# A change to a kernel

A Trainium2 kernel in raw Bass. Each change is traced through the code before it is run; then its result is given, and at the end why.

## The inputs

From the reference program:

~~~python
kernel_name = 'mk_decoder_preln_d4_seqx_r4_55d34e'
~~~

The reference program's inputs, by name, type and shape:

~~~text
x: float32 [8, 100, 256]
ctx_1024: float32 [8, 361, 256]
ctxb_2048x8: float32 [8, 361, 8]
mask_Bx1x1xS2_if1: int32 [8, 1, 1, 361]
mask_BxSxS2_bk0: bool [8, 100, 361]
L0_attn_w_q: float32 [16, 64, 256]
L0_attn_w_k: float32 [16, 64, 256]
L0_attn_w_v: float32 [16, 64, 256]
L0_attn_w_o: float32 [1024, 256]
L0_xattn_Wq: float32 [256, 256]
L0_xattn_bq: float32 [256]
L0_xattn_Wk: float32 [256, 256]
L0_xattn_bk: float32 [256]
L0_xattn_Wv: float32 [256, 256]
L0_xattn_bv: float32 [256]
L0_xattn_Wo: float32 [256, 256]
L0_xattn_bo: float32 [256]
L0_ffn_Ws1: float32 [256, 128]
L0_ffn_Ws2: float32 [128, 256]
L0_ffn_W1: float32 [8, 256, 128]
L0_ffn_W2: float32 [8, 128, 256]
L0_ffn_Wr: float32 [256, 8]
L1_attn_Wq: float32 [256, 256]
L1_attn_bq: float32 [256]
L1_attn_Wk: float32 [256, 256]
L1_attn_bk: float32 [256]
L1_attn_Wv: float32 [256, 256]
L1_attn_bv: float32 [256]
L1_attn_Wo: float32 [256, 256]
L1_attn_bo: float32 [256]
L1_xattn_Wq: float32 [256, 256]
L1_xattn_bq: float32 [256]
L1_xattn_Wk: float32 [256, 256]
L1_xattn_bk: float32 [256]
L1_xattn_Wv: float32 [256, 256]
L1_xattn_bv: float32 [256]
L1_xattn_Wo: float32 [256, 256]
L1_xattn_bo: float32 [256]
L1_ffn_gate_w: float32 [256, 8]
L1_ffn_gate_b: float32 [8]
L1_ffn_w1: float32 [8, 256, 1024]
L1_ffn_b1: float32 [8, 1024]
L1_ffn_w2: float32 [8, 1024, 256]
L1_ffn_b2: float32 [8, 256]
L1_ffn_ws1: float32 [256, 1024]
L1_ffn_bs1: float32 [1024]
L1_ffn_ws2: float32 [1024, 256]
L1_ffn_bs2: float32 [256]
L2_attn_delta: float32 [256, 2, 1]
L2_attn_alpha: float32 [256, 2, 1]
L2_attn_beta: float32 [256, 2, 1]
L2_attn_gamma: float32 [256, 2]
L2_attn_omega: float32 [256]
L2_xattn_Wq: float32 [256, 256]
L2_xattn_Wkv: float32 [512, 256]
L2_xattn_Wout: float32 [256, 256]
L2_ffn_Wr: float32 [8, 256]
L2_ffn_W1: float32 [8, 256, 1024]
L2_ffn_W2: float32 [8, 1024, 256]
L3_attn_q_c: float32 [64, 256]
L3_attn_beta: float32 [16]
L3_attn_Wq: float32 [256, 256]
L3_attn_bq: float32 [256]
L3_attn_Wk: float32 [256, 256]
L3_attn_bk: float32 [256]
L3_attn_Wv: float32 [256, 256]
L3_attn_bv: float32 [256]
L3_attn_Wo: float32 [256, 256]
L3_attn_bo: float32 [256]
L3_xattn_Wq: float32 [256, 256]
L3_xattn_Wk: float32 [256, 256]
L3_xattn_Wv: float32 [256, 256]
L3_xattn_Wo: float32 [256, 256]
L3_xattn_bo: float32 [256]
L3_ffn_Wg: float32 [256, 256]
L3_ffn_bg: float32 [256]
L3_ffn_We: float32 [8, 256, 256]
L3_ffn_be: float32 [8, 256]
~~~

## The kernel

This version passes the check below. Parts that the changes do not touch are left out, as marked.

~~~python
from contextlib import ExitStack
import numpy as np
import concourse.bass as bass
from concourse import mybir
B, S, E = 8, 100, 256
P = 128
KC = E // P
SKV = 361
CH = 121
NCH = 3
PADKV = CH * NCH
LAST = SKV - CH * (NCH - 1)
EPS = 1e-5
NEG = -1e30
NE = 8
# ... lines 16 to 27 left out
        self.ident = ctx.enter_context(nc.sbuf_tensor("ident", [P, P], F32))
        self.stats = ctx.enter_context(nc.sbuf_tensor("stats", [S, B, 6], F32))
        self.moments = ctx.enter_context(nc.sbuf_tensor("moments", [S, B, 2], F32))
        self.std = ctx.enter_context(nc.sbuf_tensor("std", [S, B, 1], F32))
        self.rstd = ctx.enter_context(nc.sbuf_tensor("rstd", [S, B, 1], F32))
        self.wide = ctx.enter_context(nc.psum_tensor("wide", [P, 4, 512], F32))
        self.turned = ctx.enter_context(nc.psum_tensor("turned", [P, 2, 512], F32))
        self.summed = ctx.enter_context(nc.psum_tensor("summed", [P, 2, 512], F32))
        self.tiles = None
# ... lines 37 to 71 left out
    for _ in range(count):
# ... lines 73 to 84 left out
    def load(self, sp, net, which=(0, 1, 2)):
# ... lines 86 to 89 left out
        for (b0, _), loaded in zip(self.parts, self.loaded):
            if b0 == b:
                engine.wait_ge(loaded, 16)
class RowTiles:
    def __init__(self, net, ctx, name):
        self.kt = ctx.enter_context(net.nc.sbuf_tensor(name + "_kt", [P, 2, B, KC, PADKV], F32))
        self.q4 = ctx.enter_context(net.nc.sbuf_tensor(name + "_q4", [P, 2, B, KC, S], F32))
class Ahead:
    KEYS = [("k", b, m) for b in range(B) for m in range(KC)]
    V_PARTS = ((0, 2), (2, NCH))
    def __init__(self, net, ctx):
        self.net = net
        self.kt = ctx.enter_context(net.nc.sbuf_tensor("ahead_kt", [P, B, KC, SKV], F32))
# ... lines 103 to 105 left out
    def values(self, b0, b1):
        return [("v", b, i) for b in range(b0, b1) for i in range(2)]
# ... lines 108 to 111 left out
    def project(self, pe, what, u):
# ... lines 113 to 118 left out
        for c in range(*self.V_PARTS[i]):
            at = (c - self.V_PARTS[i][0]) * E
# ... lines 121 to 136 left out
class Soon:
    KEYS = [(b, m) for b in range(B) for m in range(KC)]
    V_PARTS = ((0, 2), (2, NCH))
    SLOTS = 4
    WIDTH = 16 * 17 + 32 - 17
    QUERIES = ((0, 4), (4, 7), (7, B))
    def __init__(self, net, ctx):
        def sb(name, shape):
            return ctx.enter_context(net.nc.sbuf_tensor("soon_" + name, shape, F32))
        self.net = net
        self.wk, self.wv = sb("wk", [P, KC, E]), sb("wv", [P, KC, E])
        self.bk, self.bv = sb("bk", [P, KC]), sb("bv", [P, E])
        self.energy, self.gates = sb("energy", [CH, B * NCH, 8]), sb("gates", [CH, B * NCH])
        self.kd = sb("kd", [P, self.SLOTS, KC, PADKV])
        self.v1 = sb("v1", [CH, B, NCH, self.WIDTH])
        self.late_qt = sb("late_qt", [P, B // 2, KC, S])
        self.keys_loaded, self.values_loaded, self.energy_loaded = (net.nc.alloc_semaphore(name=f"soon_{n}_loaded") for n in ("keys", "values", "energy"))
        self.kt_spread = [net.nc.alloc_semaphore(name=f"soon_kt{n}_spread") for n in range(B // 2)]
        self.q_spread = [net.nc.alloc_semaphore(name=f"soon_q{n}_spread") for n in range(len(self.QUERIES))]
    def load(self, sp):
        dram = self.net.dram
# ... lines 158 to 175 left out
def l0_attn(net):
    nc, dram = net.nc, net.dram
    H, D = 16, 64
    HD = H * D
    MC = HD // P
    PAIRS = B // 2
    OCTETS = 2 * B
    PS = 2 * S
    J = MC // 2
    HALF = HD // 2
    order = [("xt", 0, 0)]
    order += [(w, 0, i) for w in "qk" for i in (0, 1)]
    early, late = {}, {}
    for o in range(OCTETS):
        pair, at = divmod(o, 4)
# ... lines 191 to 210 left out
    with ExitStack() as ctx:
        def sb(name, shape, dt=F32):
            return ctx.enter_context(nc.sbuf_tensor("l0a_" + name, shape, dt))
# ... lines 214 to 218 left out
        qt, kt = sb("qt", [P, 2, MC, PS]), sb("kt", [P, 2, MC, PS])
# ... lines 220 to 225 left out
        yt = sb("yt", [P, 2, MC, S])
        sem = {n: net.sem("l0a_" + n) for n in (
            "x0_loaded", "x1_loaded", "ident_loaded", "qk0_loaded", "qk1_loaded", "causal_loaded", "wv_loaded", "wo_loaded",
            "var_ready", "std_ready", "xn_ready", "unit_psum", "unit0_free", "unit1_free", "unit2_free",
            "s_psum", "s_taken", "s_ready", "e_ready", "p_ready", "pt_psum", "pt_ready", "y_psum", "y_ready")}
        unit_free = [sem[f"unit{i}_free"] for i in range(RING)]
        scored, turned, weighed = net.wide[0:S, 0:2, 0:J * S], net.turned[0:S, :, 0:J * S], net.summed[:, 1, 0:J * S]
        ring = (net.wide[:, 2, :], net.wide[:, 3, :], net.summed[:, 0, :])
# ... lines 234 to 241 left out
                sp.dma_start(net.ident[:], dram["ident"]).then_inc(sem["ident_loaded"], 16)
# ... lines 243 to 288 left out
                                pe.wait_ge(sem["y_ready"], 2 * n + m // J + 1)
# ... lines 290 to 321 left out
                        pe.wait_ge(sem["y_ready"], o)
# ... lines 323 to 327 left out
                                last.then_inc(sem["y_psum"], 1)
# ... lines 329 to 342 left out
                pe.wait_ge(sem["y_ready"], OCTETS - 1)
# ... lines 344 to 369 left out
                    act.wait_ge(sem["y_psum"], 2 * o + 2)
                    act.activation(yt[:, o // 2 % 2, o % 2 * J:(o % 2 + 1) * J, :], weighed.rearrange("p (j s) -> p j s", j=J),
                                   ACT.Copy).then_inc(sem["y_ready"], 1)
# ... lines 373 to 413 left out
                def divide(o):
                    dve.wait_ge(sem["e_ready"], o + 1)
                    dve.tensor_reduce(rs[:], pr[:, o % 2], X_AX, ALU.add)
                    dve.drain()
                    dve.reciprocal(rs[:], rs[:])
                    dve.drain()
                    dve.tensor_tensor(pr[:, o % 2], pr[:, o % 2], rs[:].unsqueeze(3).broadcast_to([S, 2, J, S]), ALU.mult).then_inc(sem["p_ready"], 1)
                def normal(pair):
                    if pair >= 2:
                        wait_written(dve, ("xt", pair - 2, 0))
                    for a in range(2):
                        last = normalise(dve, net, xn[:, pair % 2, a, :], 2 * pair + a)
                    last.then_inc(sem["xn_ready"], 1)
                def moments(b0, b1):
                    for b in range(b0, b1):
                        dve.bn_stats(net.stats[:, b, :], net.x[:, b, :])
                    dve.drain()
                    for b in range(b0, b1):
                        dve.bn_aggr(net.moments[:, b, :], net.stats[:, b, :])
                    dve.drain()
                    dve.tensor_scalar(net.std[:, b0:b1], net.moments[:, b0:b1, 1:2], EPS, None, ALU.add).then_inc(sem["var_ready"], 1)
# ... lines 435 to 438 left out
                def add(b):
                    what = ("out", b, b // (B - 1))
                    wait_written(dve, what)
                    dve.tensor_tensor(net.x[:, b, :], net.x[:, b, :], ring[unit[what] % RING][0:S, 0:E], ALU.add).then_inc(unit_free[unit[what] % RING], 1)
# ... lines 443 to 462 left out
def cross_attn16(net, name, rope=False, biases=False, key_mask=False, fresh=False, spread=False):
    nc, dram = net.nc, net.dram
    H, D, V, Q = 16, 16, 32, 4
# ... lines 466 to 468 left out
    SCALE = D ** -0.5
    R = 32
# ... lines 471 to 473 left out
    LOW = 400
    HALF = B // 2
# ... lines 476 to 478 left out
    kt, q4 = net.tiles.kt, net.tiles.q4
    with ExitStack() as ctx:
        def sb(n, shape, dt=F32):
            return ctx.enter_context(nc.sbuf_tensor(name + "_" + n, shape, dt))
# ... lines 483 to 486 left out
        qt = both[:, B * KC * S:2 * B * KC * S].rearrange("p (b k s) -> p b k s", k=KC, b=B)
        sums = both[:].rearrange("p (b g s) -> p b g s", b=B, g=NQ)
        if rope:
            bq = sb("bq", [P, KC])
# ... lines 491 to 510 left out
        yt = sb("yt", [P, 2, KC, S])
        delta = sb("delta", [S, 2, E])
        sem = {n: net.sem(name + "_" + n) for n in (
            "wk_loaded", "wv_loaded", "wq_loaded", "wo_loaded", "rope_loaded", "words_loaded", "row_loaded",
            "var_ready", "std_ready", "ones_ready", "q4_clear", "kt_clear", "mask_ready", "mask_stored", "valid_ready",
            "unit_psum", "unit0_free", "unit1_free", "unit2_free", "unit3_free", "xn_ready", "xt_ready", "some_ready", "moved", "keys_rotated", "q_rotated", "q_scaled",
            "v_psum", "v_ready", "k_ready", "q_ready", "kt0_spread", "kt1_spread", "kt2_spread", "q0_spread", "q1_spread",
            "kt0_pool", "kt1_pool", "kt2_pool", "q0_pool", "q1_pool", "mask_spread",
# ... lines 519 to 522 left out
        q_spread = [sem[f"q{i}_spread"] for i in range(2)]
# ... lines 524 to 527 left out
        wide = net.wide
# ... lines 529 to 531 left out
        order = []
# ... lines 533 to 558 left out
        with nc.Block() as block:
            @block.sync
            def _(sp):
# ... lines 562 to 575 left out
                if key_mask:
# ... lines 577 to 579 left out
                    for jj in range(2):
                        sp.dma_start(kt[W::R, jj], dram_mask.partition_broadcast(Q)).then_inc(sem["mask_spread"], 16)
                def spread_queries(half):
                    if fresh and half == 0:
                        sp.wait_ge(sem["q4_clear"], 1)
                    sp.wait_ge(sem["q_ready"], KC * (half + 1))
                    for j in range(0, P // D, 1 if fresh else 2):
                        to = R * (j % Q) + 1
                        sp.dma_start(q4[to:to + D, j // Q, half * HALF:(half + 1) * HALF], qt[j * D:(j + 1) * D, half * HALF:(half + 1) * HALF]).then_inc(q_spread[half], 16)
                def spread_keys(group):
                    b0, b1 = GROUPS[group]
                    if fresh:
                        sp.wait_ge(sem["kt_clear"], b1 // 2)
                    else:
                        sp.wait_ge(sem["kt_clear"], 1)
                        sp.wait_ge(sem["k_ready"], KC * b1)
# ... lines 596 to 601 stand in the diff
                    spread_keys(1)
                    spread_queries(1)
                    spread_keys(2)
            @block.tensor
            def _(pe):
                if not spread:
                    keep_busy(pe, net, 18 if fresh else 12)
                def project(what):
# ... lines 610 to 631 left out
                def values(b):
                    if b >= 2:
                        pe.wait_ge(v_free, b - 1)
                    for c in range(NCH):
                        bank = v_bank[c // 2][0:rows_of(c), b % 2, (c % 2) * E:(c % 2 + 1) * E]
                        for k in range(KC):
                            last = pe.matmul(bank, ctxt[:, b, k, c * CH:c * CH + rows_of(c)], wv[:, k, :], start=k == 0, stop=k == KC - 1)
                    last.then_inc(sem["v_psum"], 1)
# ... lines 640 to 675 left out
                def weigh(n):
# ... lines 677 to 686 left out
                def back(b):
                    pe.wait_ge(sem["sums_ready"], NQ * (b + 1))
                    if b >= 2:
                        pe.wait_ge(sem["y_ready"], b - 1)
                    for g in range(NQ):
                        last = pe.transpose(wide[0:S, b % 2, g * P:(g + 1) * P], sums[:, b, g, :], net.ident[:])
                    last.then_inc(sem["back_psum"], 1)
                def turn_y(b):
                    pe.wait_ge(sem["y_ready"], b + 1)
                    if b >= 2:
                        pe.wait_ge(sem["yt_ready"], b - 1)
                    for k in range(KC):
                        last = pe.transpose(wide[:, 2 + b % 2, k * S:(k + 1) * S], y[:, b % 2].rearrange("s h d -> s (h d)")[:, k * P:(k + 1) * P], net.ident[0:S, 0:S])
                    last.then_inc(sem["yt_psum"], 1)
# ... lines 701 to 703 left out
                    pe.wait_ge(sem["yt_ready"], b + 1)
# ... lines 705 to 728 left out
                                pe.wait_ge(sem["wq_loaded"], 32 if biases else 16)
# ... lines 730 to 734 left out
                    pe.wait_ge(sem["wq_loaded"], 32 if biases else 16)
# ... lines 736 to 796 left out
                def values(b):
                    act.wait_ge(sem["v_psum"], b + 1)
                    for c in range(NCH):
                        last = act.activation(values_of(b, c), values_psum(b, c), ACT.Copy)
                    last.then_inc(sem["v_ready"], 1)
# ... lines 802 to 810 left out
                    act.drain().then_inc(sem["q_ready"], KC)
# ... lines 812 to 842 left out
                    last.then_inc(sem["yt_ready"], 1)
                def take(n):
                    act.wait_ge(sem["w_psum"], n + 1)
                    act.activation(sums[:, n // NQ, n % NQ, :], scored[0][:, LOW:LOW + S], ACT.Copy).then_inc(sem["sums_ready"], 1)
# ... lines 847 to 893 left out
                    pool.wait_ge(sem["q_ready"], KC * (half + 1))
# ... lines 895 to 968 left out
                        dve.wait_ge(sem["wq_loaded"], 32)
                dve.wait_ge(sem["ones_ready"], 1)
                def values(b):
                    dve.wait_ge(sem["v_psum"], b + 1)
                    for c in range(NCH):
                        last = dve.tensor_copy(values_of(b, c), values_psum(b, c))
                    last.then_inc(v_free, 1)
# ... lines 976 to 984 left out
                    dve.drain().then_inc(sem["q_ready"], 1)
# ... lines 986 to 1023 left out
                def divide(b):
                    if b >= 2:
                        dve.wait_ge(sem["yt_psum"], b - 1)
                    dve.tensor_tensor(y[:, b % 2], got(b)[:, :, 0:D], rs[:, b % 2].unsqueeze(2).broadcast_to([S, H, D]), ALU.mult).then_inc(sem["y_ready"], 1)
# ... lines 1028 to 1030 left out
                def add(b):
                    if bo is not None:
                        dve.tensor_tensor(net.x[:, b, :], net.x[:, b, :], delta[:, b % 2], ALU.add)
                    else:
                        dve.wait_ge(sem["out_psum"], b + 1)
                        dve.tensor_tensor(net.x[:, b, :], net.x[:, b, :], net.turned[0:S, b % 2, 0:E], ALU.add).then_inc(sem["out_done"], 1)
# ... lines 1037 to 1060 left out
    D = 64
    SCALE = D ** -0.5
    HALF = B // 2
# ... lines 1064 to 1066 left out
    order = [("x", a, 0) for a in range(HALF)] + [("q", half, m) for half in range(2) for m in range(KC)]
# ... lines 1068 to 1072 left out
        def sb(n, shape, dt=F32):
            return ctx.enter_context(nc.sbuf_tensor("l2x_" + n, shape, dt))
# ... lines 1075 to 1078 left out
        xt, qt = sb("xt", [P, KC, B, S]), sb("qt", [P, KC, B, S])
# ... lines 1080 to 1084 left out
        yt = sb("yt", [P, 2, KC, S])
        sem = {n: net.sem("l2x_" + n) for n in (
            "wq_loaded", "wo_loaded", "words_loaded", "var_ready", "std_ready", "cleared", "xn_ready",
            "unit_psum", "unit0_free", "unit1_free", "unit2_free", "unit3_free", "s_psum", "m_ready", "e_ready", "p_ready", "t_psum", "pt_ready",
            "y_psum", "yt_ready", "out_psum", "out_done")}
        unit_free = [sem[f"unit{i}_free"] for i in range(RING)]
        ring = (net.wide[:, 2, :], net.wide[:, 3, :], net.summed[:, 0, :], net.summed[:, 1, :])
        turned = net.turned[0:CH, :, 0:NCH * S]
# ... lines 1093 to 1152 left out
                    last.then_inc(sem["y_psum"], 1)
                def add(b):
                    if b == 0:
                        pe.wait_ge(sem["wo_loaded"], 16)
                    pe.wait_ge(sem["yt_ready"], b + 1)
                    for k in range(KC):
                        last = pe.matmul(added(b), yt[:, b % 2, k, :], wo[:, k, :], start=k == 0, stop=k == KC - 1)
                    last.then_inc(sem["out_psum"], 1)
                for a in range(HALF):
                    project(("x", a, 0))
                pe.wait_ge(sem["wq_loaded"], 16)
# ... lines 1164 to 1204 left out
                        act.wait_ge(sem["y_psum"], u - 1)
                    act.activation(pt[:, u % 2].rearrange("k r c s -> k r (c s)"), turned, ACT.Copy).then_inc(sem["pt_ready"], 1)
                def copy_yt(b):
                    act.wait_ge(sem["y_psum"], 2 * b + 2)
                    if b >= 2:
                        act.wait_ge(sem["out_psum"], b - 1)
                    act.activation(yt[:, b % 2].rearrange("p k s -> p (k s)"), weighed(b), ACT.Copy).then_inc(sem["yt_ready"], 1)
# ... lines 1212 to 1244 left out
                def divide(u):
                    dve.wait_ge(sem["e_ready"], u + 1)
                    dve.reciprocal(rs[:, u % 2], rs[:, u % 2])
                    dve.drain()
                    for r in range(2):
                        last = dve.tensor_scalar(pr[:, u % 2, r, 0:SKV], pr[:, u % 2, r, 0:SKV], rs[:, u % 2, r:r + 1], None, ALU.mult)
                    last.then_inc(sem["p_ready"], 1)
                def add(b):
                    dve.wait_ge(sem["out_psum"], b + 1)
                    dve.tensor_tensor(net.x[:, b, :], net.x[:, b, :], added(b), ALU.add).then_inc(sem["out_done"], 1)
# ... lines 1255 to 1269 left out
def top_two_vector(dve, net, t, gap_ready, exp_ready, both=None, both_ready=None):
# ... lines 1271 to 1307 left out
    SLOTS = 3
    YB = 4
    HALF = B * S // 2
    HALF_B = B // 2
    with ExitStack() as ctx:
        def sb(n, shape, dt=F32):
            return ctx.enter_context(nc.sbuf_tensor("l0f_" + n, shape, dt))
        w1 = sb("w1", [P, SLOTS, KC, P])
        w2 = sb("w2", [P, SLOTS, E])
# ... lines 1317 to 1326 left out
        hidden = sb("hidden", [P, SLOTS, B * S])
        sem = {n: net.sem("l0f_" + n) for n in (
            "loaded", "w0", "w1", "w2", "var_ready", "std_ready", "xn_ready", "xt_psum", "xt_ready", "l_psum",
            "l_taken", "gap_ready", "exp_ready", "h_psum", "h_ready", "y_psum", "y_added")}
# ... lines 1331 to 1436 left out
def l1_attn(net):
    nc, dram = net.nc, net.dram
    H, D, V, Q, R = 16, 16, 32, 4, 32
    W = D + 1
    NQ = H // Q
    HALF = B // 2
    SQ = 3
    KT = P // D
    soon = net.soon
    AHEAD = 8
    KEYS = len(soon.KEYS)
    GROUPS = B // 2
    QUERIES = soon.QUERIES
    SCALE = D ** -0.5
    LOW = 400
    with ExitStack() as ctx:
        def sb(n, shape, dt=F32):
            return ctx.enter_context(nc.sbuf_tensor("l1a_" + n, shape, dt))
# ... lines 1455 to 1462 left out
        scratch = sb("scratch", [P, 2 * Q * NQ * S])
        xt = scratch[:, 0:KC * B * S].rearrange("p (k b s) -> p k b s", k=KC, b=B)
        sq = scratch[0:S, KC * B * S:KC * B * S + SQ * 2 * E].rearrange("s (n e) -> s n e", n=SQ)
        num, den = (scratch[0:S, i * Q * NQ * S:(i + 1) * Q * NQ * S].rearrange("s (i j t) -> s i j t", i=Q, j=NQ) for i in range(2))
# ... lines 1467 to 1471 left out
        v1 = sb("v1", [S, B, H * W + V - W])
# ... lines 1473 to 1478 stand in the diff
        rs = sb("rs", [S, H])
        y = sb("y", [S, 2, H, D])
        yt = sb("yt", [P, 2, KC, S])
        sem = {n: net.sem("l1a_" + n) for n in (
            "loaded", "var_ready", "std_ready", "xn_ready", "xt_psum", "xt_ready", "qkv_psum", "qkv_ready", "sq_ready", "sum_ready",
            "root_ready", "qk_ready", "qkt_psum", "qkt_ready", "qm_ready", "cos_psum", "cos_read", "den_ready", "wt_ready", "w_psum", "sums_ready",
            "back_psum", "y_ready", "yt_psum", "yt_ready", "out_psum", "out_done", "cleared", "padded", "x_ready",
            "moments_ready", "rstd_ready", "xm_ready", "xq_psum", "xq_ready", "wq_loaded", "q_psum", "q_taken", "q_ready", "q4_clear",
            "k_psum", "k_taken", "k_ready", "v_psum", "v_taken", "gate_sum", "gate_exp", "gate_ready")}
# ... lines 1488 to 1493 stand in the diff
            b0, b1 = QUERIES[n]
            return early_qt if n == 0 else soon.late_qt[:, b0 - HALF:b1 - HALF]
        def key_bank(u):
            return wide[:, u % 4, 0:SKV] if u < AHEAD else summed[:, 0, 0:SKV]
        with nc.Block() as block:
            @block.sync
            def _(sp):
                load_weights(sp, net, pairs, sem["loaded"])
                sp.wait_ge(sem["padded"], 1)
                for n in range(GROUPS):
                    if n == 2:
                        sp.wait_ge(sem["qkv_psum"], B)
                        sp.dma_start(wv[:], dram["l1x_wq"]).then_inc(sem["wq_loaded"], 16)
                        sp.dma_start(bq[:], dram["l1x_bq"]).then_inc(sem["wq_loaded"], 16)
                    sp.wait_ge(sem["k_ready"], 2 * KC * (n + 1))
                    slot = 2 * (n % 2)
                    for j in range(KT):
# ... lines 1511 to 1522 stand in the diff
                    b, m = soon.KEYS[u]
                    if u >= AHEAD + 2:
                        pe.wait_ge(sem["v_taken"], 2 * (u - AHEAD - 1))
                    elif u == AHEAD + 1:
# ... lines 1527 to 1532 left out
                def project_values(b, i):
                    if i == 0:
                        pe.wait_ge(sem["k_taken"], min(AHEAD + b + 2, KEYS))
# ... lines 1536 to 1571 left out
                def cosines(b, pair):
# ... lines 1573 to 1582 left out
                def weigh(b):
# ... lines 1584 to 1593 left out
                def back(b):
                    pe.wait_ge(sem["sums_ready"], b + 1)
                    if b >= 1:
                        pe.wait_ge(sem["y_ready"], b)
                    for g in range(NQ):
                        last = pe.transpose(turned[0:S, 1, g * P:(g + 1) * P], sums[:, b % 2, g, :], net.ident[:])
                    last.then_inc(sem["back_psum"], 1)
                def turn_y(b):
                    pe.wait_ge(sem["y_ready"], b + 1)
                    if b >= 1:
                        pe.wait_ge(sem["out_done"], b)
                    for k in range(KC):
                        last = pe.transpose(summed[:, 1, k * S:(k + 1) * S],
                                            y[:, b % 2].rearrange("s h d -> s (h d)")[:, k * P:(k + 1) * P], net.ident[0:S, 0:S])
                    last.then_inc(sem["yt_psum"], 1)
                def project(b):
                    pe.wait_ge(sem["yt_ready"], b + 1)
                    for k in range(KC):
                        last = pe.matmul(summed[0:S, 1, E:2 * E], yt[:, b % 2, k, :], wo[:, k, :], start=k == 0, stop=k == KC - 1)
                    last.then_inc(sem["out_psum"], 1)
                def turn_next(b):
# ... lines 1615 to 1619 left out
                    if b >= 1:
                        pe.wait_ge(sem["xq_ready"], b)
                    for k in range(KC):
                        last = pe.transpose(wide[:, k, LOW:LOW + S], xn[:, b % 2, k * P:(k + 1) * P], net.ident[0:S, 0:S])
                    last.then_inc(sem["xq_psum"], 1)
                def project_queries(n):
                    b0, b1 = QUERIES[n]
                    if n == 0:
                        pe.wait_ge(sem["wq_loaded"], 32)
                        pe.wait_ge(sem["cos_read"], 2 * B)
                    pe.wait_ge(sem["xq_ready"], b1)
                    if n >= 1:
                        pe.wait_ge(sem["q_taken"], n)
                    at = b0 % HALF
# ... lines 1634 to 1640 stand in the diff
                    project_keys(u)
                for b in range(B):
                    turn_x(b)
                    if b % 2 == 1:
                        project_keys(4 + b // 2)
                pe.wait_ge(sem["loaded"], n_loaded)
                pe.wait_ge(sem["k_taken"], AHEAD)
                for b in range(B):
                    project_x(b)
                    if b >= B - 2:
                        turn_qk(b - B + 2)
# ... lines 1652 to 1682 stand in the diff
                    b, m = soon.KEYS[u]
                    act.wait_ge(sem["k_psum"], u + 1)
                    if u >= AHEAD and u % (2 * KC) == 0:
                        act.wait_ge(soon.kt_spread[b // 2 - 2], 16 * KT)
                    act.activation(soon.kd[:, b % soon.SLOTS, m, 0:SKV], key_bank(u), ACT.Identity, bias=soon.bk[:, m:m + 1]).then_inc(sem["k_taken"], 1)
                    act.drain().then_inc(sem["k_ready"], 1)
                def copy_xt(b):
                    act.wait_ge(sem["xt_psum"], b + 1)
                    act.activation(xt[:, :, b, :], turned[:, b % 2, 0:KC * S].rearrange("p (k s) -> p k s", k=KC), ACT.Copy).then_inc(sem["xt_ready"], 1)
# ... lines 1692 to 1699 left out
                def copy_qkt(b):
                    act.wait_ge(sem["qkt_psum"], b + 1)
                    if b >= 2:
                        act.wait_ge(sem["cos_psum"], Q * (b - 1))
# ... lines 1704 to 1744 left out
                def deviation(b):
                    act.wait_ge(sem["moments_ready"], b + 1)
                    act.activation(net.std[:, b, :], net.moments[:, b, 1:2], ACT.Ln, bias=eps[:])
                    act.drain()
                    act.activation(net.rstd[:, b, :], net.std[:, b, :], ACT.Exp, scale=-0.5).then_inc(sem["rstd_ready"], 1)
                def copy_next(b):
                    act.wait_ge(sem["xq_psum"], b + 1)
# ... lines 1752 to 1759 stand in the diff
                    if n >= 4:
# ... lines 1761 to 1770 left out
            def _(pool):
                def mask(b):
                    pool.wait_ge(sem["qkt_ready"], b + 1)
                    if b >= 2:
                        pool.wait_ge(sem["cos_psum"], Q * (b - 1))
# ... lines 1776 to 1794 left out
                pool.wait_ge(sem["loaded"], n_loaded)
# ... lines 1796 to 1803 stand in the diff
                    if n == B - 1:
                        pool.wait_ge(sem["w_psum"], B)
                        pool.memset(net.tiles.q4[:], 0.0)
# ... lines 1807 to 1810 left out
            def _(dve):
# ... lines 1812 to 1841 left out
                def weights(b, pair):
                    if b >= 2:
                        dve.wait_ge(sem["w_psum"], b - 1)
                    dve.wait_ge(sem["den_ready"], 2 * b + pair + 1)
                    banks = slice(2 * pair, 2 * pair + 2)
                    dve.tensor_tensor(wt[:, b % 2, banks].rearrange("s i j t -> s (i j t)"), den[:, banks].rearrange("s i j t -> s (i j t)"),
                                      num[:, banks].rearrange("s i j t -> s (i j t)"), ALU.mult).then_inc(sem["wt_ready"], 1)
                def take(b):
                    dve.wait_ge(sem["w_psum"], b + 1)
                    if b >= 2:
                        dve.wait_ge(sem["back_psum"], b - 1)
                    dve.tensor_copy(sums[:, b % 2], turned[:, 0, 0:NQ * S].rearrange("p (g s) -> p g s", g=NQ)).then_inc(sem["sums_ready"], 1)
                def values(b, i):
# ... lines 1855 to 1861 left out
                def divide(b):
# ... lines 1863 to 1871 left out
                def add(b):
                    dve.wait_ge(sem["out_psum"], b + 1)
                    dve.tensor_tensor(net.x[:, b, :], net.x[:, b, :], summed[0:S, 1, E:2 * E], ALU.add).then_inc(sem["out_done"], 1)
# ... lines 1875 to 1887 left out
                dve.reciprocal(soon.gates[:], soon.gates[:]).then_inc(sem["gate_ready"], 1)
                def moments(b):
                    dve.drain()
                    dve.bn_stats(net.stats[:, b, :], net.x[:, b, :])
                    dve.drain()
                    dve.bn_aggr(net.moments[:, b, :], net.stats[:, b, :])
                    dve.drain().then_inc(sem["moments_ready"], 1)
                def normal(b):
                    dve.wait_ge(sem["rstd_ready"], b + 1)
                    if b >= 2:
                        dve.wait_ge(sem["xq_psum"], b - 1)
                    normalise(dve, net, xn[:, b % 2, :], b).then_inc(sem["xm_ready"], 1)
                def queries(n):
                    b0, b1 = QUERIES[n]
                    dve.wait_ge(sem["q_psum"], n + 1)
                    for m in range(KC):
                        last = dve.tensor_scalar(queries_of(n)[:, :, m, :], wide[:, 2 + m, 0:(b1 - b0) * S].rearrange("p (b s) -> p b s", s=S), bq[:, m:m + 1], SCALE,
# ... lines 1905 to 1938 stand in the diff
    nc, dram = net.nc, net.dram
    F = 1024
    FC = F // P
    TOP = 2
    NT = (TOP * B * S + NE * (P - 1)) // P
    MOST = -(-B * S // P)
    SLOTS = 3
    W1, W2 = KC * F, FC * E
    WORDS = W1 + W2 + FC + E
    RT = 2
    CR = RT * S
# ... lines 1950 to 1955 left out
    with ExitStack() as ctx:
        def sb(n, shape, dt=F32):
            return ctx.enter_context(nc.sbuf_tensor("l1f_" + n, shape, dt))
# ... lines 1959 to 1963 left out
        tiles, partition, steps = sb("tiles", [P, NT]), sb("partition", [P, NT]), sb("steps", [P, MOST])
# ... lines 1965 to 1985 left out
        hidden = sb("hidden", [P, FC, CR])
        plus = sb("plus", [S, RT, E])
        out = sb("out", [P, 2, E])
        back = sb("back", [S, TOP * B, E])
# ... lines 1990 to 2119 left out
                def project(u):
                    if u >= 4:
                        pe.wait_ge(unit_free[u % 4], u // 4)
                    ahead.project(pe, units[u], u).then_inc(sem["unit_psum"], 1)
# ... lines 2124 to 2280 left out
        def sb(n, shape, dt=F32):
            return ctx.enter_context(nc.sbuf_tensor("l2a_" + n, shape, dt))
# ... lines 2283 to 2307 left out
                def project(u):
                    if u >= 4:
                        pe.wait_ge(unit_free[u % 4], u // 4)
                    ahead.project(pe, units[u], u).then_inc(sem["unit_psum"], 1)
# ... lines 2312 to 2386 left out
def l2_ffn(net):
    nc, dram = net.nc, net.dram
    F = 1024
    FC = F // P
    TOP = 2
    ROWS = B * S * TOP
    RT = ROWS // NE // S
    CR = RT * S
    SLOTS = 4
    RING = 4
    V_PARTS = ((0, 2), (2, NCH))
    AHEAD = 4
    kd, v1 = net.given.kd, net.given.v1
    H, D = 16, 16
    W = D + 1
    order = [("k", b, m) for b in range(B) for m in range(KC)] + [("v", b, i) for b in range(B) for i in range(2)]
# ... lines 2403 to 2406 left out
    with ExitStack() as ctx:
        def sb(n, shape, dt=F32):
            return ctx.enter_context(nc.sbuf_tensor("l2f_" + n, shape, dt))
        w1 = sb("w1", [P, SLOTS, KC, F])
        w2 = sb("w2", [P, SLOTS, FC, E])
# ... lines 2412 to 2425 left out
        placei = sb("placei", [S, TOP * B], U32)
# ... lines 2427 to 2432 stand in the diff
        sorted_y = nc.dram_tensor("sorted_y", (ROWS, E), F32).ap()
        sem = {n: net.sem("l2f_" + n) for n in (
# ... lines 2435 to 2441 stand in the diff
        stored = (sem["stored0"], sem["stored1"])
        unit_free = [sem[f"unit{i}_free"] for i in range(RING)]
        with nc.Block() as block:
            @block.sync
            def _(sp):
                def load_expert(e):
                    sp.dma_start(w1[:, e % SLOTS], dram["l2f_w1"][e]).then_inc(w_loaded[e % SLOTS], 16)
                    sp.dma_start(w2[:, e % SLOTS], dram["l2f_w2"][e]).then_inc(w_loaded[e % SLOTS], 16)
                def load_rows(e):
                    sp.dma_start(rows[:, e % SLOTS], sorted_x.rearrange("(e r s) d -> e s r d", r=RT, s=S)[e]).then_inc(r_loaded[e % SLOTS], 16)
# ... lines 2452 to 2487 left out
            def _(pe):
                keep_busy(pe, net, 18)
                def project(what):
# ... lines 2491 to 2500 left out
                    else:
                        for c in range(*V_PARTS[i]):
                            at = (c - V_PARTS[i][0]) * E
# ... lines 2504 to 2532 left out
                for what in order[COUNTED:2 * (B + AHEAD)]:
                    project(what)
                def turn(e):
# ... lines 2536 to 2538 left out
                    for c in range(RT):
# ... lines 2540 to 2545 stand in the diff
                for e in range(NE):
                    pe.wait_ge(sem["rt_ready"], e + 1)
                    pe.wait_ge(w_loaded[e % SLOTS], 32 * (e // SLOTS + 1))
                    for f in range(FC):
                        if e * FC + f >= 4:
                            pe.wait_ge(sem["h_ready"], e * FC + f - 3)
# ... lines 2552 to 2568 stand in the diff
                norm_stats_scalar(act, net, sem["var_ready"], sem["std_ready"])
                act.preload_act_table(ACT.Gelu)
                for b in range(B):
                    act.wait_ge(sem["xt_psum"], b + 1)
                    act.activation(xt[:, :, b % 2, :], turned[:, b % 2, 0:KC * S].rearrange("p (k s) -> p k s", k=KC), ACT.Copy).then_inc(sem["xt_ready"], 1)
                def copy_unit(what):
# ... lines 2575 to 2578 left out
                    if kind == "k":
                        act.activation(kd[:, b, i, 0:SKV], bank[:, 0:SKV], ACT.Copy).then_inc(unit_free[u % RING], 1)
                    else:
                        for c in range(*V_PARTS[i]):
                            at = (c - V_PARTS[i][0]) * E
# ... lines 2584 to 2605 left out
            def _(dve):
# ... lines 2607 to 2650 left out
                dve.tensor_reduce(place[:], mine[:], X_AX, ALU.add)
                dve.drain()
# ... lines 2653 to 2661 stand in the diff
                dve.reciprocal(t.prob[0][:], t.den[:])
                dve.drain()
                dve.tensor_tensor(t.prob[1][:], t.exp[:], t.prob[0][:], ALU.mult)
                dve.drain()
                for b in range(B):
                    for k in range(TOP):
                        dve.wait_ge(gathered[k * B + b], 16)
                        dve.scalar_tensor_tensor(out=net.x[:, b, :], in0=back[:, k * B + b, :], scalar=t.prob[k][:, b, :],
# ... lines 2670 to 2672 left out
def l3_attn(net):
    nc, dram = net.nc, net.dram
    H, D, C, T = 16, 16, 64, B
    R, G = 32, 4
    HC = H * C
    TOKENS = S * T
# ... lines 2679 to 2686 left out
    order = [("x", a, 0) for a in range(T // 2)] + [("k", 0, 0), ("k", 0, 1)] + [("a", 0, j) for j in range(4)]
# ... lines 2688 to 2693 left out
    with ExitStack() as ctx:
        def sb(n, shape, dt=F32):
            return ctx.enter_context(nc.sbuf_tensor("l3a_" + n, shape, dt))
# ... lines 2697 to 2701 left out
        bq, qs, sel = sb("bq", [P, 2, KC]), sb("qs", [P, 2, KC]), sb("sel", [P, 2])
# ... lines 2703 to 2710 left out
        kt, qt = sb("kt", [P, KC, TOKENS]), sb("qt", [P, KC, 2, TOKENS])
# ... lines 2712 to 3093 left out
        def sb(n, shape, dt=F32):
            return ctx.enter_context(nc.sbuf_tensor("l3f_" + n, shape, dt))
# ... lines 3096 to 3171 left out
                def normal(b, slot, first):
                    if not first:
                        dve.wait_ge(sem["xt_psum"], b - 1)
                    normalise(dve, net, xn[:, slot, :], b).then_inc(sem["xn_ready"], 1)
# ... lines 3176 to 3291 left out
def back(net):
    with ExitStack() as ctx:
        net.ahead = Ahead(net, ctx)
        l1_ffn(net)
        l2_attn(net)
        l2_cross(net)
# ... lines 3298 to 3352 left out
~~~

## The check

Each version is built for the chip and then run in the instruction-level simulator with its race detector on. The run must end, and the outputs must be finite and agree with the reference within bounds. A version can fail by a data race, a semaphore race, a deadlock, NaN or inf, wrong values, a read of memory that it has not written, or a refusal by the build. The simulator fills memory that was never written with NaN and refuses most reads of bytes that still belong to an earlier tile. The race detector takes semaphore waits and drains, with what follows from them, as order. Queue order serves between TensorE's matmuls and transposes, except in the row-tile case below; on another engine it does not order a compute instruction's write after an earlier compute instruction's read, whatever the distance. It also counts as data races, when nothing orders them, two engines on one PSUM bank and 32-partition quadrant, reads included; two matmuls from different row tiles of one tiling mode into one bank and quadrant; and two Pool instructions in which different Q7 cores both read or both write the same 16 partitions, the cores being counted from each operand's start partition. A wait on an engine's compute instruction covers its earlier compute instructions. Most reads of SBUF or PSUM bytes last written under another tensor's name are refused, padding included.

## Change 1, to the kernel above

~~~diff
--- before.py
+++ after.py
@@ -596,6 +596,11 @@
                     for j in range(0, P // D, 1 if fresh else 2):
                         to = R * (j % Q) + 1
                         sp.dma_start(kt[to:to + D, j // Q, b0:b1], kd[j * D:(j + 1) * D, b0:b1]).then_inc(kt_spread[group], 16)
+                if spread:
+                    for n, (b0, b1) in enumerate(net.soon.QUERIES[1:], 1):
+                        for j in range(P // D):
+                            to = R * (j % Q) + 1
+                            sp.dma_start(q4[to:to + D, j // Q, b0:b1], net.soon.late_qt[j * D:(j + 1) * D, b0 - HALF:b1 - HALF]).then_inc(net.soon.q_spread[n], 16)
                 if not spread:
                     spread_keys(0)
                     spread_queries(0)
@@ -1473,6 +1478,7 @@
         shift, eps = sb("shift", [S, 1]), sb("eps", [S, 1])
         bq = sb("bq", [P, KC])
         xq = wqk[:].rearrange("p k e -> p (k e)")[:, 0:KC * HALF * S].rearrange("p (k b s) -> p k b s", k=KC, b=HALF)
+        xq_late = scratch[:, 2 * KC * HALF * S:3 * KC * HALF * S].rearrange("p (k b s) -> p k b s", k=KC, b=HALF)
         early_qt = scratch[:, 0:HALF * KC * S].rearrange("p (b k s) -> p b k s", b=HALF, k=KC)
         wt = net.tiles.q4[0:S].rearrange("s r b k t -> s (r b k t)").rearrange("s (n i j t) -> s n i j t", n=2, i=Q, j=NQ)
         sums = sb("sums", [P, 2, NQ, S])
@@ -1488,6 +1494,8 @@
         wide, turned, summed = net.wide, net.turned, net.summed
         def bank_and_place(h):
             return (h % 8) // 2, 2 * (h // 8) + h % 2
+        def next_x(b):
+            return xq if b < HALF else xq_late
         def heads(b):
             return v1[:, b, 0:H * W].rearrange("s (h w) -> s h w", w=W)
         def queries_of(n):
@@ -1511,12 +1519,11 @@
                         to = R * (j % Q) + 1
                         sp.dma_start(net.tiles.kt[to:to + D, j // Q, 2 * n:2 * n + 2], soon.kd[j * D:(j + 1) * D, slot:slot + 2]).then_inc(soon.kt_spread[n], 16)
                 sp.wait_ge(sem["q4_clear"], 1)
-                for n, (b0, b1) in enumerate(QUERIES):
-                    sp.wait_ge(sem["q_ready"], n + 1)
-                    for j in range(KT):
-                        to = R * (j % Q) + 1
-                        sp.dma_start(net.tiles.q4[to:to + D, j // Q, b0:b1], queries_of(n)[j * D:(j + 1) * D]).then_inc(soon.q_spread[n], 16)
-                sp.wait_ge(soon.q_spread[0], 16 * KT)
+                sp.wait_ge(sem["q_ready"], 1)
+                b0, b1 = QUERIES[0]
+                for j in range(KT):
+                    to = R * (j % Q) + 1
+                    sp.dma_start(net.tiles.q4[to:to + D, j // Q, b0:b1], early_qt[j * D:(j + 1) * D]).then_inc(soon.q_spread[0], 16)
             @block.tensor
             def _(pe):
                 def project_keys(u):
@@ -1634,7 +1641,7 @@
                     for m in range(KC):
                         for k in range(KC):
                             last = pe.matmul(wide[:, 2 + m, 0:(b1 - b0) * S], wv[:, k, m * P:(m + 1) * P],
-                                             xq[:, k, at:at + b1 - b0, :].rearrange("p b s -> p (b s)"), start=k == 0, stop=k == KC - 1)
+                                             next_x(b0)[:, k, at:at + b1 - b0, :].rearrange("p b s -> p (b s)"), start=k == 0, stop=k == KC - 1)
                     last.then_inc(sem["q_psum"], 1)
                 pe.wait_ge(soon.keys_loaded, 32)
                 for u in range(4):
@@ -1652,31 +1659,51 @@
                 pe.wait_ge(sem["qkv_ready"], B)
                 pe.wait_ge(sem["cleared"], 1)
                 pe.wait_ge(soon.values_loaded, 32)
-                for n in range(B + 4):
+                def warm(count):
+                    for _ in range(count):
+                        pe.matmul(turned[:, 0, 0:P], net.ident[:], net.ident[:], start=True, stop=True)
+                for n in range(B):
                     if n >= 4:
                         turn_next(n - 4)
-                    if n < B:
-                        cosines(n, 0)
-                        project_keys(AHEAD + n)
-                    if 1 <= n <= B:
+                    cosines(n, 0)
+                    project_keys(AHEAD + n)
+                    if n >= 1:
                         weigh(n - 1)
-                    if 3 <= n <= B + 2:
+                    if n >= 3:
                         project(n - 3)
-                    if n < B:
-                        cosines(n, 1)
-                    if 1 <= n <= B:
+                    cosines(n, 1)
+                    if n >= 1:
                         project_values(n - 1, 0)
-                    if 2 <= n <= B + 1:
+                    if n >= 2:
                         back(n - 2)
                     if n + 2 < B:
                         turn_qk(n + 2)
-                    if 1 <= n <= B:
+                    if n >= 1:
                         project_values(n - 1, 1)
-                    if 2 <= n <= B + 1:
+                    if n >= 2:
                         turn_y(n - 2)
-                    for i, (_, b1) in enumerate(QUERIES):
-                        if n == max(b1 + 3, B):
-                            project_queries(i)
+                turn_next(B - 4)
+                weigh(B - 1)
+                project(B - 3)
+                back(B - 2)
+                project_queries(0)
+                project_values(B - 1, 0)
+                turn_y(B - 2)
+                project_values(B - 1, 1)
+                back(B - 1)
+                turn_next(B - 3)
+                project(B - 2)
+                warm(6)
+                turn_y(B - 1)
+                warm(10)
+                project(B - 1)
+                turn_next(B - 2)
+                project_queries(1)
+                warm(10)
+                turn_next(B - 1)
+                warm(6)
+                project_queries(2)
+                warm(10)
             @block.scalar
             def _(act):
                 def copy_keys(u):
@@ -1752,8 +1779,8 @@
                     if b + 4 < B:
                         act.wait_ge(sem["cos_psum"], Q * (b + 4) + 2)
                     if b == HALF:
-                        act.wait_ge(sem["q_psum"], 1)
-                    act.activation(xq[:, :, b % HALF, :], wide[:, 0:KC, LOW:LOW + S], ACT.Copy).then_inc(sem["xq_ready"], 1)
+                        act.wait_ge(sem["wt_ready"], 2 * B)
+                    act.activation(next_x(b)[:, :, b % HALF, :], wide[:, 0:KC, LOW:LOW + S], ACT.Copy).then_inc(sem["xq_ready"], 1)
                 for n in range(B + 4):
                     if 3 <= n <= B + 2:
                         copy_yt(n - 3)
@@ -1796,8 +1823,8 @@
                 for b in range(2):
                     mask(b)
                 pool.wait_ge(sem["xn_ready"], B)
+                pool.wait_ge(sem["gate_ready"], 1)
                 pool.tensor_tensor(net.x[:], net.x[:], bo[:].unsqueeze(1).broadcast_to([S, B, E]), ALU.add).then_inc(sem["x_ready"], 1)
-                pool.wait_ge(sem["gate_ready"], 1)
                 for n in range(B):
                     if n + 2 < B:
                         mask(n + 2)
@@ -1905,34 +1932,46 @@
                                                  ALU.add, ALU.mult)
                     last.then_inc(sem["q_taken"], 1)
                     dve.drain().then_inc(sem["q_ready"], 1)
-                dve.wait_ge(sem["x_ready"], 1)
-                for n in range(B + 4):
+                for n in range(B):
                     if n == HALF - 2:
                         inverse(HALF)
-                    if 1 <= n <= B:
+                    if n >= 1:
                         take(n - 1)
-                    if 3 <= n <= B + 2:
+                    if n == 3:
+                        dve.wait_ge(sem["x_ready"], 1)
+                    if n >= 3:
                         add(n - 3)
                         moments(n - 3)
                     if n + 2 < B:
                         shorten(n + 2)
-                    if n < B:
-                        weights(n, 0)
-                    if 1 <= n <= B:
+                    weights(n, 0)
+                    if n >= 1:
                         values(n - 1, 0)
-                    if 2 <= n <= B + 1:
+                    if n >= 2:
                         divide(n - 2)
-                    if 1 <= n <= B:
+                    if n >= 3:
+                        normal(n - 3)
+                    if n >= 1:
                         values(n - 1, 1)
-                    if n < B:
-                        weights(n, 1)
-                    if 3 <= n <= B + 2:
-                        normal(n - 3)
-                    if n == B:
-                        dve.wait_ge(sem["wq_loaded"], 32)
-                    for i, (_, b1) in enumerate(QUERIES):
-                        if n == max(b1 + 3, B):
-                            queries(i)
+                    weights(n, 1)
+                dve.wait_ge(sem["wq_loaded"], 32)
+                take(B - 1)
+                add(B - 3)
+                moments(B - 3)
+                divide(B - 2)
+                queries(0)
+                values(B - 1, 0)
+                normal(B - 3)
+                values(B - 1, 1)
+                divide(B - 1)
+                add(B - 2)
+                moments(B - 2)
+                normal(B - 2)
+                add(B - 1)
+                moments(B - 1)
+                normal(B - 1)
+                queries(1)
+                queries(2)
                 dve.drain()
 @sublayer
 def l1_ffn(net):
@@ -2427,6 +2466,7 @@
         rows = sb("rows", [S, SLOTS, RT, E])
         rt = sb("rt", [P, 2, KC, CR])
         hidden = sb("hidden", [P, FC, CR])
+        yt = sb("yt", [P, 2, KC, CR])
         out = sb("out", [S, 2, RT, E])
         back = sb("back", [S, TOP * B, E])
         sorted_x = nc.dram_tensor("sorted_x", (ROWS, E), F32).ap()
@@ -2435,7 +2475,7 @@
             "loaded", "wk_loaded", "wv_loaded", "w0", "w1", "w2", "w3", "r0", "r1", "r2", "r3", "var_ready", "std_ready", "xn_ready",
             "xt_psum", "xt_ready", "l_psum", "gap_ready", "exp_ready", "both_ready", "count_psum", "place_ready", "scattered", "padded",
             "unit_psum", "unit0_free", "unit1_free", "unit2_free", "unit3_free", "rt_psum", "rt_ready", "h_psum", "h_ready",
-            "y_psum", "y_ready", "stored0", "stored1")}
+            "y_psum", "yt_ready", "o_psum", "y_ready", "stored0", "stored1")}
         gathered = [net.sem(f"l2f_gathered{i}") for i in range(TOP * B)]
         wide, turned, summed = net.wide, net.turned, net.summed
         w_loaded, r_loaded = ([sem[f"{n}{slot}"] for slot in range(SLOTS)] for n in ("w", "r"))
@@ -2540,6 +2580,23 @@
                         for k in range(KC):
                             last = pe.transpose(turned[:, c, k * S:(k + 1) * S], rows[:, e % SLOTS, c, k * P:(k + 1) * P], net.ident[0:S, 0:S])
                     last.then_inc(sem["rt_psum"], 1)
+                def weigh(e):
+                    if e >= 1:
+                        pe.wait_ge(sem["yt_ready"], e)
+                    for m in range(KC):
+                        for f in range(FC):
+                            if m == 0:
+                                pe.wait_ge(sem["h_ready"], e * FC + f + 1)
+                            last = pe.matmul(summed[:, 0, m * CR:(m + 1) * CR], w2[:, e % SLOTS, f, m * P:(m + 1) * P], hidden[:, f, :], start=f == 0, stop=f == FC - 1)
+                    last.then_inc(sem["y_psum"], 1)
+                def turn_out(e):
+                    pe.wait_ge(sem["yt_ready"], e + 1)
+                    if e >= 1:
+                        pe.wait_ge(sem["y_ready"], e)
+                    for c in range(RT):
+                        for m in range(KC):
+                            last = pe.transpose(summed[0:S, 1, c * E + m * P:c * E + (m + 1) * P], yt[:, e % 2, m, c * S:(c + 1) * S], net.ident[:])
+                    last.then_inc(sem["o_psum"], 1)
                 turn(0)
                 for what in order[2 * (B + AHEAD) - RING:2 * (B + AHEAD)]:
                     pe.wait_ge(unit_free[unit[what] % RING], unit[what] // RING + 1)
@@ -2552,17 +2609,15 @@
                         for k in range(KC):
                             last = pe.matmul(wide[:, f % 4, 0:CR], w1[:, e % SLOTS, k, f * P:(f + 1) * P], rt[:, e % 2, k, :], start=k == 0, stop=k == KC - 1)
                         last.then_inc(sem["h_psum"], 1)
+                    if e >= 1:
+                        turn_out(e - 1)
                     if e + 1 < NE:
                         turn(e + 1)
-                    if e >= 1:
-                        pe.wait_ge(sem["y_ready"], e)
-                    for c in range(RT):
-                        for f in range(FC):
-                            if c == 0:
-                                pe.wait_ge(sem["h_ready"], e * FC + f + 1)
-                            last = pe.matmul(summed[0:S, c, 0:E], hidden[:, f, c * S:(c + 1) * S], w2[:, e % SLOTS, f, :], start=f == 0, stop=f == FC - 1)
-                    last.then_inc(sem["y_psum"], 1)
-                for what in order[2 * (B + AHEAD):]:
+                    weigh(e)
+                rest = order[2 * (B + AHEAD):]
+                project(rest[0])
+                turn_out(NE - 1)
+                for what in rest[1:]:
                     project(what)
             @block.scalar
             def _(act):
@@ -2653,9 +2708,11 @@
                 dve.tensor_copy(placei[:], place[:].rearrange("s k b -> s (k b)")).then_inc(sem["place_ready"], 1)
                 for e in range(NE):
                     dve.wait_ge(sem["y_psum"], e + 1)
+                    dve.tensor_copy(yt[:, e % 2], summed[:, 0, 0:KC * CR].rearrange("p (m s) -> p m s", m=KC)).then_inc(sem["yt_ready"], 1)
+                    dve.wait_ge(sem["o_psum"], e + 1)
                     if e >= 2:
                         dve.wait_ge(stored[e % 2], 16 * (e // 2))
-                    dve.tensor_copy(out[:, e % 2], summed[0:S, :, 0:E]).then_inc(sem["y_ready"], 1)
+                    dve.tensor_copy(out[:, e % 2], summed[0:S, 1, :].rearrange("s (c e) -> s c e", c=RT)).then_inc(sem["y_ready"], 1)
                 dve.wait_ge(sem["exp_ready"], 1)
                 dve.tensor_scalar(t.den[:], t.exp[:], 1.0, None, ALU.add)
                 dve.drain()
~~~

### Trace

1. Hunks in order.
 - `cross_attn16`, sync: when `spread`, DMAs `net.soon.late_qt` into `q4` for `QUERIES[1:]`, incrementing `soon.q_spread[1]` and `[2]`.
 - `l1_attn`: new view `xq_late` over `scratch[:, 1600:2400]`, and a selector `next_x`.
 - `l1_attn`, sync: only query group 0 is sent; the waits on `q_ready` 2 and 3 and the closing wait on `soon.q_spread[0]` go.
 - `l1_attn`, PE: the tail is unrolled; `warm` writes `turned[:, 0, 0:128]`; `project_queries` reads `next_x(b0)`.
 - ACT: `copy_next(4)` waits on `wt_ready` 16 instead of `q_psum` 1.
 - Pool: the `gate_ready` wait precedes the add into `net.x`.
 - DVE: the tail is unrolled, `x_ready` is waited at n == 3, `normal` comes earlier.
 - `l2_ffn`: new `yt` [P,2,2,200], semaphores `yt_ready` and `o_psum`, functions `weigh` and `turn_out`; y goes through summed bank 0, a DVE copy, transposes into bank 1 and a second copy.

2. Late query DMAs. `QUERIES` is (0,4), (4,7), (7,8). In `cross_attn16`, `HALF` is 4, so the source slices are `late_qt[..., 0:3]` and `3:4`, into `q4` batches 4:7 and 7:8; `late_qt` has 4 batches. `P // D` is 8, so each semaphore still reaches 128. Is the source written first? `queries(1)` and `queries(2)` end in `dve.drain()` inside the l1 block, and the DMAs are issued in a later block. `late_qt` belongs to `soon`, so its name is unchanged. `q4` was cleared by Pool before sync passed `q4_clear`. The block boundary orders engine instructions, as the reuse of every sublayer's tensors already requires.

3. `xq_late`. Who else uses columns 1600:2400? `den` is `scratch[0:S, 1600:3200]`, and `sq` starts at 1600. The last reader of `den` is `weights(7, 1)`, the 16th `wt_ready`. `copy_next(4)` waits for `wt_ready` 16, so its write follows. Columns 0:800 hold `early_qt`, with no overlap. `project_queries(1)` uses at = 0 and batches 0:3; group 2 uses at = 3, one batch. Both wait for `xq_ready` b1, 7 and 8. The dropped `q_psum` wait protected `xq`, which is no longer overwritten.

4. `early_qt` overlaps `num`, which DVE reads in `weights(7, 0)`; queue order alone does not order the later write. `take(7)` waits `w_psum` 8, and PE's `weigh(7)` needs the weights, so `queries(0)` follows those reads through PE. `moments(5)` also drains between them.

5. Tail of l1 by hand for deadlock.
 - After the loop, PE's `turn_next(4)` needs `normal(4)`, done by DVE at n = 7.
 - `weigh(7)` feeds `take(7)`. `project(5)` needs `copy_yt(5)`, at ACT's n = 8, and feeds `add(5)`.
 - `back(6)` needs `take(6)` and `divide(5)`; it feeds `divide(6)`. `project_queries(0)` feeds `queries(0)`.
 - `turn_y(6)` needs `y_ready` 7 and `out_done` 6, both earlier on DVE. `back(7)` needs `sums_ready` 8.
 - `turn_next(5)` needs `normal(5)`, which needs moments from `add(5)`.
 - `project(6)` needs `copy_yt(6)`. `turn_y(7)` needs `divide(7)` and `add(6)`; `add(6)` needs only `project(6)`.
 - `project(7)` feeds `add(7)`. `project_queries(1)` needs `copy_next(6)`, after `turn_next(6)`. `queries(1)` stands after `normal(7)`, which needs `xq_psum` 6 and `rstd_ready` 8, neither dependent on q.
 - `project_queries(2)` needs `q_taken` 2.
 No cycle shows; ACT's exact order is partly left out, but its loop is unchanged.

6. `warm` and bank 0 of `turned`. Is DVE still reading it? The last reader is `take(7)`. The first `warm(6)` stands after `back(7)`, which waited `sums_ready` 8. Later DVE reads of `turned` are in bank 1 (`divide`). The matmul is fp32 128 by 128 from the loaded `ident`, with `start=True`. Closed.

7. Pool and `x_ready`. `gate_ready` comes from the DVE reciprocal before the loop, and that does not need `x_ready`. The first read of the changed `net.x` is `add(0)` at n = 3, behind the wait. DVE work at n = 0 to 2 touches other tensors. PE waits `cleared` before its loop, so values it delivers follow that Pool work.

8. Removed `sp.wait_ge(soon.q_spread[0], 16 * KT)`. Group 0's DMAs read `early_qt`, inside `l1a_scratch`, which is freed when the sublayer ends. The wait ended those reads before the end. What closes them now? No other printed line in `l1_attn` waits on `q_spread[0]`. A block boundary is not a DMA completion for these SP DMAs; the Trainium skill's DMA page says that only the completion semaphore at its full count shows it. In the next sublayer, scores for batches 0:4 need `q4`, so whatever is written after them (`sums`, weights, `y`, `yt`, `delta`) follows the wait there. Only what is written earlier, such as loads of `wo` or biases, could land on those 3,200 bytes unordered. Whether one does depends on allocations left out in both sublayers. The exposure is real; its overlap is not shown.

9. `l2_ffn` shapes. RT = 2, CR = 200. `weigh` writes `summed[:, 0, 0:400]`, 1,600 bytes, in one bank; m = 0 is complete before m = 1 starts, so the cleared bits do no harm (the Trainium skill's PSUM page). Stationary is w2 [128,128], moving is `hidden` [128,200]. `turn_out` takes [128,100] to [100,128] with the full identity, filling 512 columns of bank 1. The second copy splits these as c, e, matching c*E + m*P.

10. `l2_ffn` order. `weigh(e)` waits `yt_ready` e, so bank 0 has been read; `turn_out(e)` waits `yt_ready` e+1 and `y_ready` e, so bank 1 has been read. `yt[e%2]` is rewritten at e+2, after DVE waited `o_psum` e+1. Cycle test: at e = 0 DVE waits `o_psum` 1; PE issues `turn_out(0)` after expert 1's h loop, whose rows `turn(1)` turned at e = 0, and four weight slots exist. Middle, e = 4: `turn_out(3)` needs `y_ready` 3, from `turn_out(2)`. Last: `project(rest[0])`, one of eight, uses the unit ring, then `turn_out(7)`. `y_psum` still comes once per expert after all `hidden` and `w2` reads. `yt` adds 3,200 bytes; the full total cannot be formed.

11. Weighing. Arithmetic, bank order and tail dependencies close. The one open place is step 8, a possible race depending on placement, and most of the next sublayer's writes stand behind `q_spread[0]`. The riskiest closed access is `copy_next(4)` into `xq_late`, closed by `act.wait_ge(sem["wt_ready"], 2 * B)`. The forecast is a narrow pass, with a data race as the alternative.

Verdict before the run: it passes the check (chance of passing: 57 in 100).

### Result

The version failed with a data race.

~~~text
RaceCondition: Single-core race (core 0)
WRITE(l1x_bo) without proper synchronization with prior op READ(l1a_scratch) that updates soon_q0_spread to 16, but this WRITE only waited on soon_q0_spread >= 0 since its last clear or decrement (17 increments before that are not counted). Both are SDMA packets (numbered per (queue, engine) ring, over the whole run, in the order their producers registered them): prior is packets on HWDGE queue of SP (qSPDynamicHW) engines 0,1,2,3,4,5,6,7,8,9,10,11,12,13,14,15 (#115 on engine 0); current is packets on HWDGE queue of SP (qSPDynamicHW) engines 0,1,2,3,4,5,6,7,8,9 (#124 on engine 0): the two DMAs [cut]
Prior Instruction I-4784 :  SP DMACopy wait:S[l1a_q_ready]>=1 out=[dt.float32@early_q4_set+3200:[[3200, 16], [1, 800]]] in=[dt.float32@l1a_scratch_set:[[3200, 16], [1, 800]]] queue=qSPDynamicHW mode=Copy oob_is_err=True cce_op=AluOpType.bypass single_packet=False ant_dge_precooked=False  update:S[soon_q0_spread]+=16
Current Instruction I-6324 :  SP DMACopy out=[dt.float32@l1x_bo_set:[[256, 100], [1, 256]]] in=[dt.float32@l1x_bo_dram_set:[[0, 100], [1, 256]]] queue=qSPDynamicHW mode=Copy oob_is_err=True cce_op=AluOpType.bypass single_packet=False ant_dge_precooked=True  update:S[l1x_wo_loaded]+=16
~~~

## Why change 1 failed

Another version passed the same check. Against the failing version (the hunks that bear on the fault; one other is left out):

~~~diff
--- before.py
+++ after.py
@@ -149,7 +149,7 @@
         self.energy, self.gates = sb("energy", [CH, B * NCH, 8]), sb("gates", [CH, B * NCH])
         self.kd = sb("kd", [P, self.SLOTS, KC, PADKV])
         self.v1 = sb("v1", [CH, B, NCH, self.WIDTH])
-        self.late_qt = sb("late_qt", [P, B // 2, KC, S])
+        self.qt = sb("qt", [P, B, KC, S])
         self.keys_loaded, self.values_loaded, self.energy_loaded = (net.nc.alloc_semaphore(name=f"soon_{n}_loaded") for n in ("keys", "values", "energy"))
         self.kt_spread = [net.nc.alloc_semaphore(name=f"soon_kt{n}_spread") for n in range(B // 2)]
         self.q_spread = [net.nc.alloc_semaphore(name=f"soon_q{n}_spread") for n in range(len(self.QUERIES))]
@@ -1479,7 +1479,6 @@
         bq = sb("bq", [P, KC])
         xq = wqk[:].rearrange("p k e -> p (k e)")[:, 0:KC * HALF * S].rearrange("p (k b s) -> p k b s", k=KC, b=HALF)
         xq_late = scratch[:, 2 * KC * HALF * S:3 * KC * HALF * S].rearrange("p (k b s) -> p k b s", k=KC, b=HALF)
-        early_qt = scratch[:, 0:HALF * KC * S].rearrange("p (b k s) -> p b k s", b=HALF, k=KC)
         wt = net.tiles.q4[0:S].rearrange("s r b k t -> s (r b k t)").rearrange("s (n i j t) -> s n i j t", n=2, i=Q, j=NQ)
         sums = sb("sums", [P, 2, NQ, S])
         rs = sb("rs", [S, H])
@@ -1498,9 +1497,6 @@
             return xq if b < HALF else xq_late
         def heads(b):
             return v1[:, b, 0:H * W].rearrange("s (h w) -> s h w", w=W)
-        def queries_of(n):
-            b0, b1 = QUERIES[n]
-            return early_qt if n == 0 else soon.late_qt[:, b0 - HALF:b1 - HALF]
         def key_bank(u):
             return wide[:, u % 4, 0:SKV] if u < AHEAD else summed[:, 0, 0:SKV]
         with nc.Block() as block:
@@ -1523,7 +1519,7 @@
                 b0, b1 = QUERIES[0]
                 for j in range(KT):
                     to = R * (j % Q) + 1
-                    sp.dma_start(net.tiles.q4[to:to + D, j // Q, b0:b1], early_qt[j * D:(j + 1) * D]).then_inc(soon.q_spread[0], 16)
+                    sp.dma_start(net.tiles.q4[to:to + D, j // Q, b0:b1], soon.qt[j * D:(j + 1) * D, b0:b1]).then_inc(soon.q_spread[0], 16)
             @block.tensor
             def _(pe):
                 def project_keys(u):
@@ -1928,7 +1924,7 @@
                     b0, b1 = QUERIES[n]
                     dve.wait_ge(sem["q_psum"], n + 1)
                     for m in range(KC):
-                        last = dve.tensor_scalar(queries_of(n)[:, :, m, :], wide[:, 2 + m, 0:(b1 - b0) * S].rearrange("p (b s) -> p b s", s=S), bq[:, m:m + 1], SCALE,
+                        last = dve.tensor_scalar(soon.qt[:, b0:b1, m, :], wide[:, 2 + m, 0:(b1 - b0) * S].rearrange("p (b s) -> p b s", s=S), bq[:, m:m + 1], SCALE,
                                                  ALU.add, ALU.mult)
                     last.then_inc(sem["q_taken"], 1)
                     dve.drain().then_inc(sem["q_ready"], 1)
~~~

The deciding line is the one change 1 deletes from SP's `l1_attn` program, `sp.wait_ge(soon.q_spread[0], 16 * KT)`. `KT` is 8, so it held SP until all 128 increments had arrived. The eight DMAs it covered still read `early_qt`, which is `scratch[:, 0:HALF * KC * S]`: 800 floats, 3200 bytes per partition, of a sublayer-local tensor. I-4784, the first of them, is issued at `q_ready` 1.

The next sublayer reuses those bytes, and SP issues I-6324, the `l1x_bo` load, with no wait on `soon_q0_spread`. The message reports exactly that: only ">= 0" was waited on. The bo load itself is not printed; the overlap comes from the message.

The repair sources the DMA from `soon.qt` and makes `queries` write there. `soon.qt` belongs to `soon` and is not a tensor of the sublayer, so it outlives `l1_attn` and the next sublayer's own tensors do not take its bytes. This cures the race.

On a chip, the Trainium skill's DMA page says nothing orders DMAs across the 16 engines, and here one DMA uses 16 engines and the other 10. Corrupted queries are therefore permitted; with the rest of the tail running in between, they are unlikely. Not run.

The trace in hindsight. Step 8 reached the place and then discounted it. It quoted the removed `sp.wait_ge(soon.q_spread[0], 16 * KT)`, stated that a block boundary is not a DMA completion, and even named "loads of `wo` or biases". It then let "its overlap is not shown" carry the verdict to a pass.

The printed code pointed the other way. `early_qt` lies in `l1a_scratch`, allocated through `ctx`. The next sublayer allocates its tensors afresh in its own `with ExitStack() as ctx:`, and its weight and bias loads have no reason to wait on `soon.q_spread[0]`. The deleted wait was the only printed line that kept the source alive. That made a race the likelier outcome, and step 11 ranked it second.

Step 3 noted that `sq` also starts at column 1600 but closed only `den`; the last reader of `sq` was never named. Step 2 rightly passed `late_qt`, since it belongs to `soon`.

To carry over. When a change removes the last completion wait on a DMA whose source is a sublayer-local tensor, ask what else keeps that source from being reallocated. The next sublayer's early loads are the first candidates to land on it.
